# A change to a kernel

A Trainium2 kernel in raw Bass. Each change is traced through the code before it is run; then its result is given, and at the end why.

## The inputs

From the reference program:

~~~python
kernel_name = 'mk_flamingo_gated_d2_seqx_r4_308b7f'
~~~

The reference program's inputs, by name, type and shape:

~~~text
x: float32 [4, 512, 512]
ctx_1024: float32 [4, 512, 256]
fside_BxSx2_0: float32 [4, 512, 2]
g_xattn: float32 [2]
g_ffn: float32 [2]
L0_xattn_in_proj_w: float32 [512, 256]
L0_xattn_conv_w: float32 [512, 1, 4]
L0_xattn_conv_b: float32 [512]
L0_xattn_x_proj_w: float32 [48, 512]
L0_xattn_dt_proj_w: float32 [512, 16]
L0_xattn_dt_proj_b: float32 [512]
L0_xattn_A_log: float32 [512, 16]
L0_xattn_D: float32 [512]
L0_ffn_gate_w: float32 [512, 16]
L0_ffn_expert_bias: float32 [16]
L0_ffn_shared_gate_w: float32 [512, 256]
L0_ffn_shared_up_w: float32 [512, 256]
L0_ffn_shared_down_w: float32 [256, 512]
L0_ffn_experts_gate_up: float32 [16, 512, 512]
L0_ffn_experts_down: float32 [16, 256, 512]
L1_xattn_Wq: float32 [512, 512]
L1_xattn_Wkv: float32 [256, 1024]
L1_xattn_Wout: float32 [512, 512]
L1_xattn_bout: float32 [512]
L1_ffn_w1: float32 [2048, 512]
L1_ffn_w2: float32 [512, 2048]
~~~

## The kernel

This version passes the check below. Parts that the changes do not touch are left out, as marked.

~~~python
from contextlib import ExitStack
import numpy as np
import concourse.bass as bass
from concourse import mybir
F32 = mybir.dt.float32
BF16 = mybir.dt.bfloat16
I32 = mybir.dt.int32
U32 = mybir.dt.uint32
U8 = mybir.dt.uint8
ALU = mybir.AluOpType
ACT = mybir.ActivationFunctionType
AX = mybir.AxisListType
P = 128
B, L, D = 4, 512, 512
# ... lines 15 to 17 left out
TB = L // P
KD = D // P
KC = DC // P
E4 = D // P
NS = 16
R = 16
EPS = 1e-5
# ... lines 25 to 39 stand in the diff
        def sem(name):
            return ctx.enter_context(nc.semaphore("m_" + name))
        ctxT = sb("ctxT", [P, 2, KC, L])
        w_in = sb("w_in", [P, KC, D])
        w_xp = sb("w_xp", [P, E4, RX])
        w_dt = sb("w_dt", [R, D])
        conv_w = sb("conv_w", [P, E4, 4])
        conv_b = sb("conv_b", [P, E4])
        dt_b = sb("dt_b", [P, E4])
        negA = sb("negA", [P, G8 * PAIRS])
# ... lines 50 to 56 left out
        conv = sb("conv", [P, E4, L])
        u = sb("u", [P, E4, L])
        xdbl = sb("xdbl", [RX, L])
        ee = sb("ee", [P, 2, L])
# ... lines 61 to 67 stand in the diff
        dt2 = sb("dt2", [P, G8, L])
        C2 = sb("C2", [P, RC, L])
        dA = sb("dA", [P, RA, L])
        hs = sb("hs", [P, RH, 2, L])
        gate = sb("gate", [P, TB, L])
        ty = sb("ty", [P, E4, L])
        py = [ctx.enter_context(nc.psum_tensor(f"m_y{i}", [P, L], F32)) for i in range(E4)]
# ... lines 75 to 81 stand in the diff
        s_cst = sem("c_stored")
        s_d2 = [sem(f"dt_doubled{i}") for i in range(E4)]
        s_ln = sem("ln_steps")
        s_sd = sem("ln_std")
# ... lines 86 to 95 left out
        s_btc = sem("b_turned_copied")
        s_dtp = sem("dt_product")
        s_abs = sem("dt_abs")
        s_rel = sem("dt_relu")
        s_e = sem("exp_neg_abs")
        s_l = sem("ln1p")
        s_q = sem("series_steps")
        s_dt = sem("dt_ready")
        s_dtu = sem("dtu_ready")
# ... lines 105 to 110 stand in the diff
        s_hc = sem("output_terms")
        s_y = sem("summed")
        s_y0 = sem("sum_started")
        s_g = sem("gated")
        s_t = sem("y_turned")
        s_add = sem("added")
        block = ctx.enter_context(nc.Block())
        def where(J):
            return J // SLOTS, J % SLOTS // E4, J % E4
        def bank(p, et):
            return first[et] if p == 0 else pm
        @block.sync
        def _(sp):
            def load_ctx(p):
                if p >= 2:
# ... lines 126 to 140 stand in the diff
            def store_c(p):
                sp.wait_ge(s_xdc, p + 1)
                sp.dma_start(c_dram[p], xdbl[C0:C0 + NS, :]).then_inc(s_cst, 16)
                sp.wait_ge(s_cst, 16 * (p + 1))
            def load_c(N):
                p, q = N // PAIRS, N % PAIRS
                if N >= RC:
                    sp.wait_ge(s_hc, E4 * (N - RC + 1))
                for i in range(2):
                    sp.dma_start(C2[64 * i:64 * i + 64, N % RC],
                                 c_dram[p:p + 1, 2 * q + i, :].partition_broadcast(64)).then_inc(s_c[N % RC], 16)
            def double(p, et):
                sp.wait_ge(s_dt, E4 * p + et + 1)
                if p >= 1:
                    sp.wait_ge(s_dA, 2 * (SLOTS * p - E4 + et + 1))
# ... lines 156 to 160 left out
            for N in range(RC):
                load_c(N)
            for et in range(E4):
                double(0, et)
            for b in range(B):
                if b + 2 < B:
                    load_ctx(b + 2)
                for q in range(RC, PAIRS):
                    load_c(b * PAIRS + q)
                if b + 1 < B:
                    store_c(b + 1)
                    N = (b + 1) * PAIRS
                    load_c(N)
                    load_c(N + 1)
                    double(b + 1, 0)
                    double(b + 1, 1)
                    load_c(N + 2)
# ... lines 178 to 190 stand in the diff
                pool.tensor_tensor(hs[:, J % RH], hs[:, J % RH],
# ... lines 192 to 199 stand in the diff
                    act.wait_ge(s_dtu, E4 * p)
                    act.wait_ge(s_xd, p)
                for et in range(E4):
                    act.wait_ge(s_cv, 4 * (E4 * p + et + 1))
                    act.activation(u[:, et], conv[:, et], ACT.Silu, bias=conv_b[:, et:et + 1]).then_inc(s_u, 1)
            def gates(b):
# ... lines 206 to 209 left out
                for t in range(TB):
                    n = b * TB + t
                    act.activation(gate[:, t], x_sb[:, n], ACT.Silu, scale=rstd[:, n:n + 1],
                                   bias=nmr[:, n:n + 1]).then_inc(s_gate, 1)
            def copy_xdbl(p):
# ... lines 215 to 217 left out
                    act.wait_ge(s_dtp, E4 * p)
                    act.wait_ge(s_bt, p)
                act.activation(xdbl[:], (py[0] if p == 0 else pm)[0:RX, :], ACT.Copy).then_inc(s_xdc, 1)
# ... lines 221 to 227 stand in the diff
                m = E4 * p + et
# ... lines 229 to 234 stand in the diff
                z = bank(p, et)
# ... lines 236 to 248 stand in the diff
                p, n, tb = N // PAIRS, N % PAIRS * 2 + k // TB, k % TB
# ... lines 250 to 262 stand in the diff
                if q == 0:
                    act.wait_ge(s_d2[et], 64 * (b + 1))
                for h in range(2):
                    j, g = 2 * J + h, 2 * et + h
                    if j >= RA:
                        act.wait_ge(s_scan, j - RA + 1)
                    act.activation(dA[:, j % RA], dt2[:, g], ACT.Exp,
                                   scale=negA[:, g * PAIRS + q:g * PAIRS + q + 1]).then_inc(s_dA, 1)
            silu(0)
            act.preload_act_table_set("natural_log_exp_and_others")
            copy_xdbl(0)
            copy_b(0)
            for et in range(E4):
# ... lines 276 to 283 stand in the diff
            for J in range(LAST):
                b, s, N, et = J // SLOTS, J % SLOTS, J // E4, J % E4
                p = b + 1
# ... lines 287 to 293 stand in the diff
                if s == 5:
                    if p < B:
                        silu(p)
                    gates(b)
                    act.preload_act_table_set("natural_log_exp_and_others")
                if p < B:
                    if s == 8:
# ... lines 301 to 312 stand in the diff
                dve.tensor_scalar(diagD[:, et], ident[:], Dcol[:, et:et + 1], None, ALU.mult).then_inc(s_diag, 1)
            def convolve(p, et):
                m = E4 * p + et
                z = bank(p, et)
# ... lines 317 to 354 stand in the diff
                dve.wait_ge(s_dbu, j + 1)
                if J >= RH and h == 0:
                    dve.wait_ge(s_y, J - RH + 1)
                dve.tensor_tensor_scan(hs[:, J % RH, h], dA[:, j % RA], pd[j % RD][:], 0.0, ALU.mult, ALU.add)\
                    .then_inc(s_scan, 1)
            def gate_sum(b, et):
                dve.wait_ge(s_gate, TB * b + et + 1)
                dve.wait_ge(s_y, SLOTS * (b + 1) - E4 + et + 1)
# ... lines 363 to 365 left out
            def add(b, et):
                dve.wait_ge(s_t, E4 * b + et + 1)
                xv = x_sb[:, b * TB:(b + 1) * TB, et * P:(et + 1) * P]
                dve.scalar_tensor_tensor(xv, (first[et] if b == B - 1 else pm)[:].rearrange("p (t c) -> p t c", t=TB),
                                         tg[:, 0:1], xv, ALU.mult, ALU.add).then_inc(s_add, 1)
            def variances():
                dve.wait_ge(s_xld, 16)
                for t in range(NT):
                    dve.bn_stats(stats[:, t], x_sb[:, t]).then_inc(s_ln, 1)
# ... lines 375 to 378 left out
                dve.tensor_scalar(rstd[:], mv[:, :, 1], EPS, None, ALU.add).then_inc(s_ln, 1)
            def ln_columns():
                dve.wait_ge(s_sd, 1)
# ... lines 382 to 394 stand in the diff
                scan(J, 0)
                scan(J, 1)
                if b >= 1 and s < E4:
                    gate_sum(b - 1, s)
                if p < B and 1 <= s <= E4:
# ... lines 400 to 416 stand in the diff
                if p == 1 and et == 0:
                    pe.wait_ge(s_dttc, 1)
                if p >= 1 and et >= 1:
                    pe.wait_ge(s_cv, 4 * (E4 * p + et))
                if p >= 3 and et == 0:
                    pe.wait_ge(s_add, E4 * (p - 2))
                for k in range(KC):
                    last = pe.matmul(bank(p, et)[:], w_in[:, k, et * P:(et + 1) * P], ctxT[:, p % 2, k],
# ... lines 425 to 430 stand in the diff
                        pe.wait_ge(s_cv, 4 * E4 * (p + 1))
                    last = pe.matmul((py[0] if p == 0 else pm)[0:RX, :], w_xp[:, et], u[:, et], start=(et == 0),
                                     stop=(et == E4 - 1), skip_group_check=True)
# ... lines 434 to 439 stand in the diff
                                        xdbl[:, t * P:(t + 1) * P], ident[0:RX, 0:RX])
                last.then_inc(s_bt, 1)
            def dt_product(p, et):
                if p == 0:
                    pe.wait_ge(s_cv, 4 * (et + 1))
# ... lines 445 to 469 stand in the diff
                    last = pe.transpose(pd[j % RD][:, t * P:(t + 1) * P], dBuT[:, N % 2, t, g], ident[:])
                last.then_inc(s_dbu, 1)
            def sums(J):
                b, q, et = where(J)
# ... lines 474 to 478 left out
                pe.wait_ge(s_hc, J + 1)
                for h in range(2):
                    last = pe.matmul(py[et][64 * h:64 * h + 64, :], fold[:], hs[:, J % RH, h], start=False, stop=True,
                                     skip_group_check=True, tile_position=(0, 64 * h))
                last.then_inc(s_y, 1)
            def turn(b, et):
                pe.wait_ge(s_g, E4 * b + et + 1)
                if b < B - 1:
                    if et == 0 and b + 2 < B:
                        pe.wait_ge(s_dttc, E4 * (b + 3))
                    if et >= 1:
                        pe.wait_ge(s_add, E4 * b + et)
                z = first[et] if b == B - 1 else pm
                if b == B - 1 and et == 0:
                    pe.wait_ge(s_add, E4 * b)
                for t in range(TB):
                    last = pe.transpose(z[:, t * P:(t + 1) * P], ty[:, et, t * P:(t + 1) * P], ident[:])
                last.then_inc(s_t, 1)
# ... lines 497 to 500 left out
            for et in range(E4):
                dt_product(0, et)
            for et in range(E4):
                turn_dtu(0, et)
            pe.wait_ge(s_diag, E4)
            pe.wait_ge(s_dttc, E4)
            turn_inputs(0, 0)
            turn_inputs(0, 1)
            for J in range(LAST):
                b, s = J // SLOTS, J % SLOTS
                p = b + 1
                if J + 1 < LAST:
                    turn_inputs(J + 1, 0)
                if J >= 2:
                    sums(J - 2)
                if J + 1 < LAST:
                    turn_inputs(J + 1, 1)
                if p < B:
                    if s < E4:
                        project(p, s)
                    if s == 6:
                        project_u(p, (0, 1))
                    if s == 7:
# ... lines 524 to 535 stand in the diff
            for et in range(E4):
                turn(B - 1, et)
NE = 16
F = 256
KF = F // P
ST = 2 * NT + NE - 1
RING = 4
def moe(nc, x_sb, ident, tg, a, xg_dram, yg_dram, s_zero, v_dram):
    with ExitStack() as ctx:
        def sb(name, shape, dt=F32):
            return ctx.enter_context(nc.sbuf_tensor("e_" + name, shape, dt))
        def sem(name):
            return ctx.enter_context(nc.semaphore("e_" + name))
# ... lines 549 to 555 left out
        bias = sb("bias", [P, NE])
# ... lines 557 to 600 left out
        s_w = sem("weights_loaded")
# ... lines 602 to 632 left out
        block = ctx.enter_context(nc.Block())
        @block.sync
        def _(sp):
            sp.dma_start(w_gate[:], a["gate_w"].rearrange("(k p) e -> p k e", p=P)).then_inc(s_w, 16)
            sp.dma_start(bias[:], a["ex_bias"].partition_broadcast(P)).then_inc(s_w, 16)
            sp.dma_start(iota[:], a["iota"].partition_broadcast(P)).then_inc(s_w, 16)
# ... lines 639 to 647 left out
            def ready(r, turn):
                sp.wait_ge(s_wl[r], turn * 32)
# ... lines 650 to 673 left out
        def _(pool):
            pool.wait_ge(s_slot, 1)
            pool.wait_ge(s_zero, 32)
# ... lines 677 to 704 left out
        def _(act):
# ... lines 706 to 720 left out
            def tile(j, par, more=True):
                act.wait_ge(s_xt, NT + 1 + j)
                act.wait_ge(s_gu, NT + j - 1)
                act.activation(xgT[:, par], pxt[par][:], ACT.Copy).then_inc(s_xtc, 1)
# ... lines 725 to 744 left out
            for t in range(NT):
# ... lines 746 to 748 left out
                act.activation(va[:, t % 2, :, 0:HD], pxt[t % 2][:].rearrange("p k c -> p (k c)")
                               .rearrange("p (h d) -> p h d", h=NH), ACT.Copy).then_inc(s_vc, 1)
        @block.vector
        def _(dve):
            for t in range(NT):
                dve.bn_stats(stats[:, t], x_sb[:, t]).then_inc(s_ln, 1)
# ... lines 755 to 758 left out
            dve.tensor_scalar(rstd[:], mv[:, :, 1], EPS, None, ALU.add).then_inc(s_ln, 1)
# ... lines 760 to 804 left out
            dve.tensor_scalar(ends[:], cnt[:, 1], float(NT), None, ALU.add).then_inc(s_ej, 1)
# ... lines 806 to 861 left out
            for t in range(NT):
                dve.wait_ge(s_gat[t % 2], 32 * (t // 2 + 1))
                for k in range(2):
                    if k == 1:
                        dve.wait_ge(s_cmb, 2 * t + 1)
                    dve.scalar_tensor_tensor(x_sb[:, t], yk[:, t % 2, k], wk[:, k, t:t + 1], x_sb[:, t],
                                             ALU.mult, ALU.add).then_inc(s_cmb, 1)
# ... lines 869 to 875 left out
        def _(pe):
# ... lines 877 to 893 left out
            def turn(n, par):
                pe.wait_ge(s_hm, n + 1)
                if not (isinstance(n, int) and n < 2):
                    pe.wait_ge(s_htc, n)
                for k in range(KF):
                    last = pe.transpose(pht[:, 2 * par + k], hm[:, par, k * P:(k + 1) * P], ident[:])
                last.then_inc(s_ht, 1)
# ... lines 901 to 980 left out
def attention_inputs(nc, x_sb, ident, a, qk_dram):
    ITEMS = 2 * KD
    N = B * ITEMS
    with ExitStack() as ctx:
        def sb(name, shape, dt=F32):
            return ctx.enter_context(nc.sbuf_tensor("q_" + name, shape, dt))
        def sem(name):
            return ctx.enter_context(nc.semaphore("q_" + name))
# ... lines 989 to 1008 left out
        parts = sb("parts", [P, 4, 3, L], BF16)
# ... lines 1010 to 1013 left out
        s_w = sem("weights_loaded")
# ... lines 1015 to 1035 left out
        block = ctx.enter_context(nc.Block())
# ... lines 1037 to 1039 left out
        def _(sp):
            sp.dma_start(posT[:], a["posT"]).then_inc(s_w0, 16)
            sp.dma_start(freq[:], a["freq"]).then_inc(s_w0, 16)
            sp.dma_start(swap[:], a["swap"]).then_inc(s_w0, 16)
            sp.dma_start(sign[:], a["sign"]).then_inc(s_w0, 16)
            sp.dma_start(ctxT[:], a["ctxT"].rearrange("(k p) t -> p k t", p=P)).then_inc(s_w, 16)
            sp.dma_start(wk[:], a["wkv"][:, 0:D].rearrange("(k p) e -> p k e", p=P)).then_inc(s_w, 16)
            sp.dma_start(wq[:], a["wq"].rearrange("(k p) e -> p k e", p=P)).then_inc(s_w, 16)
            def store(i, m):
                n = i * ITEMS + m
                sp.wait_ge(s_p3, n + 1)
                dst = qk_dram[m % 2, :, bass.ds(i, 1), m // 2].rearrange("a o p t -> p (a o) t")
                sp.dma_start(dst, parts[:, m % 4]).then_inc(s_ps[m % 4], 16)
            with sp.Fori(0, B) as i:
                for m in range(ITEMS):
                    store(i, m)
            for r in range(4):
                sp.wait_ge(s_ps[r], 16 * N // 4)
# ... lines 1058 to 1072 left out
        def _(pool):
            def steps(i, m):
                if it := at(i, m, 2):
                    n, r = it[0] * ITEMS + it[1], it[1] % 4
                    pool.wait_ge(s_p1, n + 1)
                    if late(n, 4):
                        pool.wait_ge(s_p3, n - 3)
                    pool.tensor_tensor(r1[:, r], qr[:, r], parts[:, r, 0], ALU.subtract).then_inc(s_r1, 1)
                if it := at(i, m, 3):
                    n, r = it[0] * ITEMS + it[1], it[1] % 4
                    pool.wait_ge(s_p2, n + 1)
                    pool.tensor_tensor(parts[:, r, 2], r1[:, r], parts[:, r, 1], ALU.subtract).then_inc(s_p3, 1)
            run(pool, steps, 3)
        @block.scalar
        def _(act):
# ... lines 1088 to 1124 left out
        def _(dve):
# ... lines 1126 to 1173 left out
        def _(pe):
# ... lines 1175 to 1211 left out
def attention(nc, ident, identb, a, qk_dram, v_dram, m_dram, at_dram, wo, bo, w1, s_last):
    RG = 4
    with ExitStack() as ctx:
        def sb(name, shape, dt=F32):
            return ctx.enter_context(nc.sbuf_tensor("a_" + name, shape, dt))
        def sem(name):
            return ctx.enter_context(nc.semaphore("a_" + name))
# ... lines 1219 to 1249 left out
        s_e = sem("exps")
# ... lines 1251 to 1258 left out
        block = ctx.enter_context(nc.Block())
# ... lines 1260 to 1274 left out
        def _(sp):
# ... lines 1276 to 1312 left out
            sp.dma_start(bo[:], a["bo"].partition_broadcast(P)).then_inc(s_last, 16)
# ... lines 1314 to 1316 left out
        def _(pool):
            pool.memset(ks[KR:P, :, :, :], 1.0).then_inc(s_one, 1)
            pool.wait_ge(s_one, 3)
            pool.memset(ones[:], 1.0).then_inc(s_one, 1)
            pool.wait_ge(s_one, 4)
            def repeat(i, r):
                g = no(i, r)
                pool.wait_ge(s_r, g + 1)
                if after(i, r, 2):
                    pool.wait_ge(s_w, g - 1)
                pool.tensor_tensor(rw[:, r % 2], rd[:, r % 2].unsqueeze(3).broadcast_to([P, TB, G4, 32]),
                                   ones[:].rearrange("p (t h c) -> p t h c", t=TB, h=G4), ALU.mult).then_inc(s_rw, 1)
            def step(i, r):
                g, r2 = no(i, r), r % 2
                repeat(i, r)
                pool.wait_ge(s_a, g + 1)
                for j in range(G4):
                    dst = at_dram.rearrange("b (h d) t -> (b h) d t", d=HD)[bass.ds(g * G4 + j, 1)]
                    pool.dma_start(dst.rearrange("o d t -> (o d) t"), an[32 * j:32 * j + HD, r2])\
                        .then_inc(s_o[r2], 16)
            run(pool, step)
            for r2 in range(2):
                pool.wait_ge(s_o[r2], 64 * NG // 2)
        @block.scalar
        def _(act):
            def copy_max(i, r):
# ... lines 1343 to 1346 left out
                act.activation(mT[:, r % 2], pmt[0:3 * G4 * TB], ACT.Copy).then_inc(s_mc, 1)
            def exps(i, r, h):
                g = no(i, r)
                for kt in range(TB):
# ... lines 1351 to 1353 left out
                    act.activation(pr[:, r % 2, h, kt], pst[kt % 2][:], ACT.Exp).then_inc(s_e, 1)
            def copy_values(i, r):
# ... lines 1356 to 1360 left out
                act.activation(aT[:, r % 2], ppv[:], ACT.Copy).then_inc(s_pc, 1)
# ... lines 1362 to 1373 left out
        def _(dve):
# ... lines 1375 to 1427 left out
        def _(pe):
# ... lines 1429 to 1440 left out
            def turn(i, r):
                g = no(i, r)
                pe.wait_ge(s_n, g * 4 + 4)
                if after(i, r, 1):
                    pe.wait_ge(s_mc, g)
                if after(i, r, 4):
                    pe.wait_ge(s_a, g - 3)
                pe.transpose(pmt, m3[:, r % 2].rearrange("p a c -> p (a c)"), identb[:]).then_inc(s_mt, 1)
            def by_key(i, r, h, kt):
# ... lines 1450 to 1452 left out
                if h >= 1 or kt >= 2 or after(i, r, 1):
                    pe.wait_ge(s_e, g * 16 + (h * TB + kt - 1))
                pe.matmul(pst[kt % 2][:], ks[0:KM, ring, h, kt * P:(kt + 1) * P], qs[0:KM, ring, h],
                          start=True, stop=True).then_inc(s_t, 1)
            def values(i, r, kt):
                g, ring = no(i, r), r % RG
                if kt == 0:
                    pe.wait_ge(s_lv[ring], (i + r // RG) * 16 + 16)
                    pe.wait_ge(s_e, g * 16 + 16)
                    if after(i, r, 1):
                        pe.wait_ge(s_pc, g)
                for h in range(G4):
                    last = pe.matmul(ppv[32 * h:32 * h + VW], va[:, ring, kt, h * VW:(h + 1) * VW],
                                     pr[:, r % 2, h, kt], start=(kt == 0), stop=(kt == TB - 1),
                                     tile_position=(0, 32 * h))
                if kt == TB - 1:
                    last.then_inc(s_pv, 1)
# ... lines 1470 to 1515 left out
def attention_out_and_ffn(nc, x_sb, ident, identb, tg, a, wo, bo, w1, s_w, at_dram, out):
    with ExitStack() as ctx:
        def sb(name, shape, dt=F32):
            return ctx.enter_context(nc.sbuf_tensor("f_" + name, shape, dt))
        def sem(name):
            return ctx.enter_context(nc.semaphore("f_" + name))
# ... lines 1522 to 1560 left out
        s_q = sem("weight_rounding")
# ... lines 1562 to 1580 left out
        s_x = sem("x_ready")
# ... lines 1582 to 1584 left out
        block = ctx.enter_context(nc.Block())
# ... lines 1586 to 1598 left out
        def _(sp):
            for b in range(2):
                sp.dma_start(at[:, b], at_dram[b].rearrange("(k p) t -> p k t", p=P)).then_inc(s_at[b], 16)
            sp.dma_start(w2[:], a["w2T"].rearrange("(k p) e -> p k e", p=P)).then_inc(s_w2, 16)
            for b in range(2, B):
                sp.wait_ge(s_po, TB * (b - 1))
                sp.dma_start(at[:, b % 2], at_dram[b].rearrange("(k p) t -> p k t", p=P)).then_inc(s_at[b % 2], 16)
            with sp.Fori(0, NT) as t:
                sp.wait_ge(s_x, t + 1)
                sp.dma_start(out.rearrange("(t p) d -> t p d", p=P)[bass.ds(t, 1)].rearrange("o p d -> (o p) d"),
                             x_sb[:, bass.ds(t, 1), :].rearrange("p o d -> p (o d)")).then_inc(s_o, 16)
            sp.wait_ge(s_o, 16 * NT)
        @block.gpsimd
        def _(pool):
            pool.memset(ones[:], 1.0).then_inc(s_c, 1)
            pool.memset(magic[:, 0:1], MAGIC).then_inc(s_c, 1)
            pool.memset(magic[:, 1:2], -MAGIC).then_inc(s_c, 1)
            pool.wait_ge(s_k, 1)
            for t in range(NT):
                pool.tensor_tensor(x_sb[:, t], x_sb[:, t], bo[:], ALU.add).then_inc(s_xb, 1)
        @block.scalar
        def _(act):
# ... lines 1621 to 1628 left out
            for n, (w, wq) in enumerate(((w1, w1q), (w2, w2q))):
                act.activation(w[:], w[:], ACT.Identity, scale=rms[:, n:n + 1], bias=magic[:, 0:1]).then_inc(s_q, 1)
                act.wait_ge(s_q, 2 * n + 1)
                act.activation(wq[:], w[:], ACT.Sign, bias=magic[:, 1:2]).then_inc(s_q, 1)
# ... lines 1633 to 1636 left out
            def scale(b):
# ... lines 1638 to 1641 left out
            def copy_x(b):
                for t in range(b * TB, (b + 1) * TB):
                    act.wait_ge(s_xt, t + 1)
                    act.activation(xqT[:, :, t * P:(t + 1) * P],
                                   pht[:, KH // 2 * (t % 2):KH // 2 * (t % 2) + KD], ACT.Copy).then_inc(s_xtc, 1)
# ... lines 1647 to 1656 left out
            def step(i, r):
                t, v, u = i * 2 + r, i * 2 + (r - 1), i * 2 + (r - 2)
                if has(i, r, 2):
# ... lines 1660 to 1662 left out
                    act.activation(hqT[:, r], pht[:], ACT.Copy).then_inc(s_htc, 1)
# ... lines 1664 to 1667 left out
                if has(i, r, 0):
                    for c in range(2):
# ... lines 1670 to 1673 left out
                        act.activation(h[:, r, c * 2 * L:(c + 1) * 2 * L], pup[c][:].rearrange("p a l -> p (a l)"),
                                       ACT.Gelu, scale=c1r[:, r:r + 1]).then_inc(s_h, 1)
            run(act, step, 2)
        @block.vector
        def _(dve):
            dve.wait_ge(s_w, 48)
            dve.tensor_scalar(bo[:], bo[:], tg[:, 0:1], None, ALU.mult).then_inc(s_k, 1)
            dve.memset(am[:, NT:NT + 2], 1.0)
            def add(t):
                dve.wait_ge(s_po, t + 1)
                dve.wait_ge(s_xb, t + 1)
                dve.scalar_tensor_tensor(x_sb[:, t], pdn[t % 2][:], tg[:, 0:1], x_sb[:, t], ALU.mult, ALU.add)\
                    .then_inc(s_xa, 1)
            def weight_rms():
# ... lines 1688 to 1693 left out
                dve.tensor_scalar(back[:, 1:2], back[:, 1:2], tg[:, 1:2], None, ALU.mult).then_inc(s_k, 1)
            def variance(b):
                tiles = range(b * TB, (b + 1) * TB)
                dve.wait_ge(s_xa, (b + 1) * TB)
                for t in tiles:
                    dve.bn_stats(stats[:, t], x_sb[:, t]).then_inc(s_ln, 1)
# ... lines 1700 to 1704 left out
                dve.tensor_scalar(rstd[:, cols], mv[:, cols, 1], EPS, None, ALU.add).then_inc(s_ln, 1)
# ... lines 1706 to 1744 left out
            def step(i, r):
# ... lines 1746 to 1754 left out
                if has(i, r, 2):
                    dve.wait_ge(s_dn, u + 1)
                    xt = x_sb[:, bass.ds(u, 1), :].rearrange("p o d -> p (o d)")
                    dve.scalar_tensor_tensor(xt, pdn[r][:], c2[:, r], xt, ALU.mult, ALU.add).then_inc(s_x, 1)
                if has(i, r, 0):
# ... lines 1760 to 1772 left out
                    if has(i, r, 2):
                        dve.wait_ge(s_x, t - 1)
# ... lines 1775 to 1777 left out
        def _(pe):
# ... lines 1779 to 1793 left out
            for t in range(NT):
# ... lines 1795 to 1797 left out
                for k in range(KD):
                    last = pe.transpose(pht[:, KH // 2 * (t % 2) + k], xq[:, t, k * P:(k + 1) * P], identb[:])
                last.then_inc(s_xt, 1)
            pe.wait_ge(s_xtc, NT)
            def step(i, r):
                t, u = i * 2 + r, i * 2 + (r - 2)
                if has(i, r, 2):
# ... lines 1805 to 1807 left out
                    for k in range(KH):
                        last = pe.transpose(pht[:, k], hq[:, r, k * P:(k + 1) * P], identb[:])
# ... lines 1810 to 1820 left out
                if has(i, r, 2):
                    pe.wait_ge(s_htc, u + 1)
                    if has(i, r, 4):
                        pe.wait_ge(s_x, u - 1)
# ... lines 1825 to 1828 left out
def build(nc, a, out):
    def dram(name, shape, dt=F32):
        return nc.dram_tensor(name, shape, dt, kind="Internal").ap()
    c_dram = dram("c_dram", (B, NS, L))
    xg_dram = dram("xg_dram", (ST, P, D))
# ... lines 1834 to 1838 left out
    with ExitStack() as ctx:
        x_sb = ctx.enter_context(nc.sbuf_tensor("x_sb", [P, NT, D], F32))
        ident = ctx.enter_context(nc.sbuf_tensor("ident_sb", [P, P], F32))
# ... lines 1842 to 1864 stand in the diff
            @block.gpsimd
            def _(pool):
                pool.sem_clear(range(s_zero.num + 1, mark.num))
        attention_inputs(nc, x_sb, ident, a, qk_dram)
# ... lines 1869 to 1871 left out
        s_last = ctx.enter_context(nc.semaphore("last_weights_loaded"))
        attention(nc, ident, identb, a, qk_dram, v_dram, m_dram, at_dram, wo, bo, w1, s_last)
        attention_out_and_ffn(nc, x_sb, ident, identb, tg[:, 1:4:2], a, wo, bo, w1, s_last, at_dram, out)
def laid_out(z):
    def cols(v):
        return v.reshape(E4, P).T
    def spaced(v):
        w = np.zeros((D, 96), np.float32)
        w[:, 0:16], w[:, 32:48], w[:, 64:80] = v[:, 0:16], v[:, 16:32], v[:, 32:48]
        return w
    return {
# ... lines 1883 to 1885 left out
        "g_xattn": z["g_xattn"],
        "g_ffn": z["g_ffn"],
        "in_wT": z["L0_xattn_in_proj_w"].T,
        "conv_w": z["L0_xattn_conv_w"],
        "conv_b": cols(z["L0_xattn_conv_b"]),
        "xp_wT": spaced(z["L0_xattn_x_proj_w"].T),
        "dt_wT": z["L0_xattn_dt_proj_w"].T,
        "dt_b": cols(z["L0_xattn_dt_proj_b"]),
# ... lines 1894 to 1909 left out
def constants():
# ... lines 1911 to 1914 left out
    freq = np.zeros((2, P), np.float32)
# ... lines 1916 to 1942 left out
~~~

## The check

Each version is built for the chip and then run in the instruction-level simulator with its race detector on. The run must end, and the outputs must be finite and agree with the reference within bounds. A version can fail by a data race, a semaphore race, a deadlock, NaN or inf, wrong values, a read of memory that it has not written, or a refusal by the build. The simulator fills memory that was never written with NaN and refuses most reads of bytes that still belong to an earlier tile. The race detector takes semaphore waits and drains, with what follows from them, as order. Queue order serves between TensorE's matmuls and transposes, except in the row-tile case below; on another engine it does not order a compute instruction's write after an earlier compute instruction's read, whatever the distance. It also counts as data races, when nothing orders them, two engines on one PSUM bank and 32-partition quadrant, reads included; two matmuls from different row tiles of one tiling mode into one bank and quadrant; and two Pool instructions in which different Q7 cores both read or both write the same 16 partitions, the cores being counted from each operand's start partition. A wait on an engine's compute instruction covers its earlier compute instructions. Most reads of SBUF or PSUM bytes last written under another tensor's name are refused, padding included.

## Change 1, to the kernel above

~~~diff
--- before.py
+++ after.py
@@ -25,15 +25,19 @@
 LN_VAR = 2 * NT + 1
 LN_RSTD = 2 * NT + 2
 LN_READY = 2 * NT + 3
-def mamba(nc, x_sb, ident, tg, a, c_dram, xg_dram, zeros, s_zero):
+def mamba(nc, x_sb, ident, identb, tg, a, c_dram, xg_dram, zeros, s_zero):
     G8 = 2 * E4
     PAIRS = NS // 2
     SLOTS = PAIRS * E4
     LAST = B * SLOTS
     RH, RA, RC, RD = 3, 6, 4, 3
     R0, B0, C0, RX = 0, 32, 64, 96
-    ON_ACT = {0: (0, 1), 1: (2, 3), 2: (4, 5), 3: (6, 7)}
-    NA = sum(len(v) for v in ON_ACT.values())
+    ON_ACT = {0: (0, 1), 1: (2, 3), 2: (4, 5), 3: (6,)}
+    ON_POOL = {2: (7,)}
+    def by_act(N):
+        return 3 + 7 * N
+    def by_pool(N):
+        return 2 + N
     with ExitStack() as ctx:
         def sb(name, shape, dt=F32):
             return ctx.enter_context(nc.sbuf_tensor("m_" + name, shape, dt))
@@ -61,7 +65,6 @@
         ll = sb("ll", [P, 2, L])
         small = sb("small", [P, 2, L], U8)
         dt = sb("dt", [P, E4, L])
-        dtu = sb("dtu", [P, 2, L])
         dtuT = sb("dtuT", [P, 2, TB, D])
         BT = sb("BT", [P, 2, TB, NS])
         dBuT = sb("dBuT", [P, 2, TB, G8, P])
@@ -75,7 +78,10 @@
         pd = [ctx.enter_context(nc.psum_tensor(f"m_d{i}", [P, L], F32)) for i in range(RD)]
         pm = ctx.enter_context(nc.psum_tensor("m_misc", [P, L], F32))
         first = [pm] + pd
-        s_wld = sem("weights_loaded")
+        s_win = sem("w_in_loaded")
+        s_wld = sem("constants_loaded")
+        s_wa = sem("weights_loaded")
+        s_z0 = sem("zeros_ready")
         s_xld = sem("x_loaded")
         s_ctx = [sem(f"ctx_loaded{i}") for i in range(2)]
         s_c = [sem(f"c_loaded{i}") for i in range(RC)]
@@ -105,6 +111,8 @@
         s_dtt = sem("dtu_turned")
         s_dttc = sem("dtu_turned_copied")
         s_sa = sem("inputs_scaled_act")
+        s_sp = sem("inputs_scaled_pool")
+        s_sv = sem("inputs_scaled_dve")
         s_dA = sem("decay_ready")
         s_dbu = sem("input_ready")
         s_scan = sem("scanned")
@@ -126,15 +134,13 @@
                     sp.wait_ge(s_xin, E4 * (p - 1))
                 sp.dma_start(ctxT[:, p % 2], a["ctxT"][:, p * L:(p + 1) * L].rearrange("(k p) l -> p k l", p=P))\
                     .then_inc(s_ctx[p % 2], 16)
-            sp.dma_start(w_in[:], a["in_wT"].rearrange("(k p) e -> p k e", p=P)).then_inc(s_wld, 16)
+            sp.dma_start(w_in[:], a["in_wT"].rearrange("(k p) e -> p k e", p=P)).then_inc(s_win, 16)
             load_ctx(0)
-            sp.dma_start(conv_w[:], a["conv_w"].rearrange("(t p) o k -> p t (o k)", p=P)).then_inc(s_wld, 16)
-            sp.dma_start(conv_b[:], a["conv_b"]).then_inc(s_wld, 16)
-            sp.dma_start(w_xp[:], a["xp_wT"].rearrange("(k p) e -> p k e", p=P)).then_inc(s_wld, 16)
-            sp.dma_start(w_dt[:], a["dt_wT"]).then_inc(s_wld, 16)
-            sp.dma_start(dt_b[:], a["dt_b"]).then_inc(s_wld, 16)
+            sp.dma_start(ident[:], a["ident"]).then_inc(s_wld, 16)
             sp.dma_start(negA[:], a["A2"]).then_inc(s_wld, 16)
             sp.dma_start(Dcol[:], a["Dv"]).then_inc(s_wld, 16)
+            sp.dma_start(tg[:, 0:2], a["g_xattn"].partition_broadcast(P)).then_inc(s_wld, 16)
+            sp.dma_start(tg[:, 2:4], a["g_ffn"].partition_broadcast(P)).then_inc(s_wld, 16)
             sp.dma_start(fold[:], a["fold"]).then_inc(s_wld, 16)
             load_ctx(1)
             sp.dma_start(x_sb[:], a["x"].rearrange("(t p) d -> p t d", p=P)).then_inc(s_xld, 16)
@@ -178,13 +184,46 @@
                     double(b + 1, 2)
                     double(b + 1, 3)
                     load_c(N + 3)
+            sp.wait_ge(s_z0, 1)
             for c in range(2):
                 sp.dma_start(xg_dram.rearrange("j p d -> p j d")[:, :, c * D // 2:(c + 1) * D // 2],
                              zeros[:].unsqueeze(1).broadcast_to([P, ST, D // 2])).then_inc(s_zero, 16)
         @block.gpsimd
         def _(pool):
+            pool.memset(zeros[:], 0.0).then_inc(s_z0, 1)
+            def scale_input(N, k):
+                p, n, tb = N // PAIRS, N % PAIRS * 2 + k // TB, k % TB
+                pool.tensor_scalar(dBuT[:, N % 2, tb].rearrange("p g (i c) -> p g i c", i=2)[:, :, k // TB, :],
+                                   dtuT[:, p % 2, tb].rearrange("p (g c) -> p g c", g=G8),
+                                   BT[:, p % 2, tb, n:n + 1], None, ALU.mult).then_inc(s_sp, 1)
+            def scale_inputs(N, parts):
+                pool.wait_ge(s_dttc, E4 * (N // PAIRS + 1))
+                pool.wait_ge(s_btc, N // PAIRS + 1)
+                if N >= 2:
+                    pool.wait_ge(s_dbu, 2 * E4 * (N - 1))
+                for k in parts:
+                    scale_input(N, k)
+            def add_relu(p, et):
+                m = E4 * p + et
+                pool.wait_ge(s_q, 6 * m + 6)
+                pool.wait_ge(s_rel, m + 1)
+                pool.tensor_tensor(dt[:, et], dt[:, et], ll[:, et % 2], ALU.add).then_inc(s_dt, 1)
+            def times_u(p, et):
+                m = E4 * p + et
+                pool.wait_ge(s_dt, m + 1)
+                pool.tensor_tensor(conv[:, et], dt[:, et], u[:, et], ALU.mult).then_inc(s_dtu, 1)
+            for et in range(E4):
+                add_relu(0, et)
+                times_u(0, et)
+            scale_inputs(0, (6, 7))
             for J in range(LAST):
-                N, et = J // E4, J % E4
+                N, et, s, p = J // E4, J % E4, J % SLOTS, J // SLOTS + 1
+                if N + 1 < B * PAIRS and et in ON_POOL:
+                    scale_inputs(N + 1, ON_POOL[et])
+                if p < B and s in (14, 17, 20, 23):
+                    add_relu(p, (s - 14) // 3)
+                if p < B and s in (15, 18, 21, 24):
+                    times_u(p, (s - 15) // 3)
                 if et == 0:
                     pool.wait_ge(s_c[N % RC], 32 * (N // RC + 1))
                 pool.wait_ge(s_scan, 2 * J + 2)
@@ -192,8 +231,16 @@
                                    C2[:, N % RC].unsqueeze(1).broadcast_to([P, 2, L]), ALU.mult).then_inc(s_hc, 1)
         @block.scalar
         def _(act):
-            act.wait_ge(s_wld, 16 * 9)
+            act.dma_start(conv_w[:], a["conv_w"].rearrange("(t p) o k -> p t (o k)", p=P)).then_inc(s_wa, 16)
+            act.dma_start(conv_b[:], a["conv_b"]).then_inc(s_wa, 16)
+            act.dma_start(w_xp[:], a["xp_wT"].rearrange("(k p) e -> p k e", p=P)).then_inc(s_wa, 16)
+            act.dma_start(w_dt[:], a["dt_wT"]).then_inc(s_wa, 16)
+            act.dma_start(dt_b[:], a["dt_b"]).then_inc(s_wa, 16)
+            act.wait_ge(s_wld, 16 * 6)
+            act.activation(tg[:], tg[:], ACT.Tanh)
+            act.activation(identb[:], ident[:], ACT.Copy)
             act.activation(negA[:], negA[:], ACT.Exp).then_inc(s_negA0, 1)
+            act.wait_ge(s_wa, 16 * 5)
             def silu(p):
                 if p >= 1:
                     act.wait_ge(s_y0, E4 * p)
@@ -221,7 +268,8 @@
             def copy_b(p):
                 act.wait_ge(s_bt, p + 1)
                 if p >= 2:
-                    act.wait_ge(s_sa, NA * PAIRS * (p - 1))
+                    act.wait_ge(s_sp, by_pool(PAIRS * (p - 1) - 1))
+                    act.wait_ge(s_sa, by_act(PAIRS * (p - 1) - 1))
                 src = (py[1] if p == 0 else pm)[:, 0:TB * RX].rearrange("p (t e) -> p t e", t=TB)
                 act.activation(BT[:, p % 2], src[:, :, B0:B0 + NS], ACT.Copy).then_inc(s_btc, 1)
             def logs(p, et):
@@ -229,6 +277,7 @@
                 act.wait_ge(s_dtp, m + 1)
                 if m >= 2:
                     act.wait_ge(s_dt, m - 1)
+                    act.wait_ge(s_e, m - 1)
                 if p >= 1:
                     act.wait_ge(s_d2[et], 64 * p)
                     act.wait_ge(s_dtu, m - E4 + 1)
@@ -236,13 +285,15 @@
                 act.activation(ee[:, et % 2], z[:], ACT.Abs, bias=dt_b[:, et:et + 1]).then_inc(s_abs, 1)
                 act.activation(dt[:, et], z[:], ACT.Relu, bias=dt_b[:, et:et + 1]).then_inc(s_rel, 1)
                 act.wait_ge(s_abs, m + 1)
-                act.activation(ee[:, et % 2], ee[:, et % 2], ACT.Exp, scale=-1.0).then_inc(s_e, 1)
+                act.wait_ge(s_rel, m + 1)
+                act.activation(z[:], ee[:, et % 2], ACT.Exp, scale=-1.0).then_inc(s_e, 1)
                 act.wait_ge(s_e, m + 1)
-                act.activation(ll[:, et % 2], ee[:, et % 2], ACT.Ln, bias=1.0).then_inc(s_l, 1)
+                act.activation(ll[:, et % 2], z[:], ACT.Ln, bias=1.0).then_inc(s_l, 1)
             def copy_dtu(p, et):
                 act.wait_ge(s_dtt, E4 * p + et + 1)
                 if p >= 2 and et == 0:
-                    act.wait_ge(s_sa, NA * PAIRS * (p - 1))
+                    act.wait_ge(s_sp, by_pool(PAIRS * (p - 1) - 1))
+                    act.wait_ge(s_sa, by_act(PAIRS * (p - 1) - 1))
                 act.activation(dtuT[:, p % 2, :, et * P:(et + 1) * P],
                                bank(p, et)[:].rearrange("p (t c) -> p t c", t=TB), ACT.Copy).then_inc(s_dttc, 1)
             def scale_input(N, k):
@@ -250,13 +301,13 @@
                 act.activation(dBuT[:, N % 2, tb].rearrange("p g (i c) -> p g i c", i=2)[:, :, k // TB, :],
                                dtuT[:, p % 2, tb].rearrange("p (g c) -> p g c", g=G8),
                                ACT.Copy, scale=BT[:, p % 2, tb, n:n + 1]).then_inc(s_sa, 1)
-            def scale_inputs(N, et):
-                for k in ON_ACT.get(et, ()):
-                    if k == 0:
-                        act.wait_ge(s_dttc, E4 * (N // PAIRS + 1))
-                        act.wait_ge(s_btc, N // PAIRS + 1)
-                        if N >= 2:
-                            act.wait_ge(s_dbu, 2 * E4 * (N - 1))
+            def scale_inputs(N, parts):
+                if 0 in parts:
+                    act.wait_ge(s_dttc, E4 * (N // PAIRS + 1))
+                    act.wait_ge(s_btc, N // PAIRS + 1)
+                    if N >= 2:
+                        act.wait_ge(s_dbu, 2 * E4 * (N - 1))
+                for k in parts:
                     scale_input(N, k)
             def decays(J):
                 b, q, et = where(J)
@@ -276,8 +327,7 @@
                 logs(0, et)
             for et in range(E4):
                 copy_dtu(0, et)
-            for et in range(E4):
-                scale_inputs(0, et)
+            scale_inputs(0, (0, 1, 2))
             act.wait_ge(s_negA, 1)
             decays(0)
             decays(1)
@@ -287,7 +337,7 @@
                 if J + 2 < LAST:
                     decays(J + 2)
                 if N + 1 < B * PAIRS:
-                    scale_inputs(N + 1, et)
+                    scale_inputs(N + 1, ON_ACT[et])
                 if s == 4 and b == 0:
                     act.wait_ge(s_ln, LN_VAR)
                     act.activation(rstd[:], rstd[:], ACT.Sqrt).then_inc(s_sd, 1)
@@ -301,12 +351,13 @@
                         copy_xdbl(p)
                     if s == 10:
                         copy_b(p)
-                    if 12 <= s < 16:
-                        logs(p, s - 12)
-                    if s in (16, 18, 20, 22):
-                        copy_dtu(p, (s - 16) // 2)
+                    if s in (11, 14, 17, 20):
+                        logs(p, (s - 11) // 3)
+                    if 23 <= s < 27:
+                        copy_dtu(p, s - 23)
         @block.vector
         def _(dve):
+            dve.wait_ge(s_wld, 16 * 6)
             dve.wait_ge(s_negA0, 1)
             dve.tensor_scalar(negA[:], negA[:], -1.0, None, ALU.mult).then_inc(s_negA, 1)
             for et in range(E4):
@@ -317,38 +368,34 @@
                 dve.wait_ge(s_xin, m + 1)
                 if p >= 1:
                     dve.wait_ge(s_u, E4 * p)
-                    dve.wait_ge(s_q, 6 * E4 * p)
+                    dve.wait_ge(s_dtt, m - E4 + 1)
                 dve.tensor_scalar(conv[:, et], z[:], conv_w[:, et, 3:4], None, ALU.mult).then_inc(s_cv, 1)
                 for k in range(1, 4):
                     dve.wait_ge(s_cv, 4 * m + k)
                     dve.scalar_tensor_tensor(conv[:, et, k:L], z[:, 0:L - k], conv_w[:, et, 3 - k:4 - k],
                                              conv[:, et, k:L], ALU.mult, ALU.add).then_inc(s_cv, 1)
             def series_first(p, et):
-                m, r = E4 * p + et, et % 2
-                q = conv[:, et]
+                m, q, e = E4 * p + et, conv[:, et], bank(p, et)
                 dve.wait_ge(s_e, m + 1)
                 dve.wait_ge(s_u, E4 * (p + 1))
-                dve.tensor_scalar(q, ee[:, r], -0.25, None, ALU.mult).then_inc(s_q, 1)
-                dve.tensor_scalar(small[:, r], ee[:, r], 1.0 / 32, None, ALU.is_lt).then_inc(s_q, 1)
+                dve.tensor_scalar(q, e[:], -0.25, None, ALU.mult).then_inc(s_q, 1)
+                dve.tensor_scalar(small[:, et % 2], e[:], 1.0 / 32, None, ALU.is_lt).then_inc(s_q, 1)
                 dve.wait_ge(s_q, 6 * m + 1)
-                dve.scalar_tensor_tensor(q, q, 1.0 / 3, ee[:, r], ALU.add, ALU.mult).then_inc(s_q, 1)
+                dve.scalar_tensor_tensor(q, q, 1.0 / 3, e[:], ALU.add, ALU.mult).then_inc(s_q, 1)
+            def series_last(p, et):
+                m, q, e = E4 * p + et, conv[:, et], bank(p, et)
                 dve.wait_ge(s_q, 6 * m + 3)
-                dve.scalar_tensor_tensor(q, q, -0.5, ee[:, r], ALU.add, ALU.mult).then_inc(s_q, 1)
-            def series_last(p, et):
-                m, r = E4 * p + et, et % 2
-                q = conv[:, et]
+                dve.scalar_tensor_tensor(q, q, -0.5, e[:], ALU.add, ALU.mult).then_inc(s_q, 1)
                 dve.wait_ge(s_q, 6 * m + 4)
-                dve.scalar_tensor_tensor(q, q, 1.0, ee[:, r], ALU.add, ALU.mult).then_inc(s_q, 1)
+                dve.wait_ge(s_l, m + 1)
+                dve.scalar_tensor_tensor(e[:], q, 1.0, e[:], ALU.add, ALU.mult).then_inc(s_q, 1)
                 dve.wait_ge(s_q, 6 * m + 5)
-                dve.wait_ge(s_l, m + 1)
-                dve.copy_predicated(ll[:, r], small[:, r], q).then_inc(s_q, 1)
-                dve.wait_ge(s_q, 6 * m + 6)
-                dve.wait_ge(s_rel, m + 1)
-                dve.tensor_tensor(dt[:, et], dt[:, et], ll[:, r], ALU.add).then_inc(s_dt, 1)
-                dve.wait_ge(s_dt, m + 1)
-                if m >= 2:
-                    dve.wait_ge(s_dtt, m - 1)
-                dve.tensor_tensor(dtu[:, r], dt[:, et], u[:, et], ALU.mult).then_inc(s_dtu, 1)
+                dve.copy_predicated(ll[:, et % 2], small[:, et % 2], e[:]).then_inc(s_q, 1)
+            def scale_input(N, k):
+                p, n, tb = N // PAIRS, N % PAIRS * 2 + k // TB, k % TB
+                dve.tensor_scalar(dBuT[:, N % 2, tb].rearrange("p g (i c) -> p g i c", i=2)[:, :, k // TB, :],
+                                  dtuT[:, p % 2, tb].rearrange("p (g c) -> p g c", g=G8),
+                                  BT[:, p % 2, tb, n:n + 1], None, ALU.mult).then_inc(s_sv, 1)
             def scan(J, h):
                 j = 2 * J + h
                 dve.wait_ge(s_dA, j + 1)
@@ -382,13 +429,17 @@
                 dve.reciprocal(rstd[:], rstd[:]).then_inc(s_ln, 1)
                 dve.wait_ge(s_ln, LN_RSTD)
                 dve.scalar_tensor_tensor(nmr[:], mv[:, :, 0], -1.0, rstd[:], ALU.mult, ALU.mult).then_inc(s_ln, 1)
-            dve.wait_ge(s_wld, 16 * 9)
+            dve.wait_ge(s_wa, 16 * 5)
             for et in range(E4):
                 convolve(0, et)
             variances()
             for et in range(E4):
                 series_first(0, et)
                 series_last(0, et)
+            dve.wait_ge(s_dttc, E4)
+            dve.wait_ge(s_btc, 1)
+            for k in (3, 4, 5):
+                scale_input(0, k)
             for J in range(LAST):
                 b, s = J // SLOTS, J % SLOTS
                 p = b + 1
@@ -400,17 +451,19 @@
                     convolve(p, s - 1)
                 if b == 0 and s == 4:
                     ln_columns()
-                if p < B and 13 <= s <= 20:
-                    (series_last if s % 2 == 0 else series_first)(p, (s - 13) // 2)
-                if b >= 1 and 24 <= s < 28:
-                    add(b - 1, s - 24)
+                if p < B and s in (12, 15, 18, 21):
+                    series_first(p, (s - 12) // 3)
+                if p < B and s in (13, 16, 19, 22):
+                    series_last(p, (s - 13) // 3)
+                if b >= 1 and 27 <= s < 31:
+                    add(b - 1, s - 27)
             for et in range(E4):
                 gate_sum(B - 1, et)
             for et in range(E4):
                 add(B - 1, et)
         @block.tensor
         def _(pe):
-            pe.wait_ge(s_wld, 16 * 9)
+            pe.wait_ge(s_win, 16)
             def project(p, et):
                 if et == 0:
                     pe.wait_ge(s_ctx[p % 2], 16 * (p // 2 + 1))
@@ -425,6 +478,8 @@
                                      start=(k == 0), stop=(k == KC - 1))
                 last.then_inc(s_xin, 1)
             def project_u(p, parts):
+                if p == 0:
+                    pe.wait_ge(s_wa, 16 * 5)
                 for et in parts:
                     pe.wait_ge(s_u, E4 * p + et + 1)
                     if et == 0 and p >= 1:
@@ -434,6 +489,8 @@
                 if et == E4 - 1:
                     last.then_inc(s_xd, 1)
             def turn_b(p):
+                if p == 0:
+                    pe.wait_ge(s_wld, 16 * 6)
                 pe.wait_ge(s_xdc, p + 1)
                 for t in range(TB):
                     last = pe.transpose((py[1] if p == 0 else pm)[:, t * RX:(t + 1) * RX],
@@ -445,25 +502,28 @@
                 elif et == 0:
                     pe.wait_ge(s_btc, p + 1)
                 else:
-                    pe.wait_ge(s_rel, E4 * p + et)
+                    pe.wait_ge(s_q, 6 * (E4 * p + et))
                 pe.matmul(bank(p, et)[:], w_dt[:, et * P:(et + 1) * P], xdbl[R0:R0 + R, :], start=True,
                           stop=True).then_inc(s_dtp, 1)
             def turn_dtu(p, et):
                 pe.wait_ge(s_dtu, E4 * p + et + 1)
                 if p == 0:
-                    pe.wait_ge(s_rel, et + 1)
+                    pe.wait_ge(s_q, 6 * (et + 1))
                 elif et == 0:
-                    pe.wait_ge(s_rel, E4 * (p + 1))
+                    pe.wait_ge(s_q, 6 * E4 * (p + 1))
                 else:
                     pe.wait_ge(s_dttc, E4 * p + et)
                 for t in range(TB):
-                    last = pe.transpose(bank(p, et)[:, t * P:(t + 1) * P], dtu[:, et % 2, t * P:(t + 1) * P], ident[:])
+                    last = pe.transpose(bank(p, et)[:, t * P:(t + 1) * P], conv[:, et, t * P:(t + 1) * P], ident[:])
                 last.then_inc(s_dtt, 1)
             def turn_inputs(J, h):
                 N, et = J // E4, J % E4
                 j, g = 2 * J + h, 2 * et + h
                 if et == 0 and h == 0:
-                    pe.wait_ge(s_sa, NA * (N + 1))
+                    pe.wait_ge(s_sa, by_act(N))
+                    pe.wait_ge(s_sp, by_pool(N))
+                    if N == 0:
+                        pe.wait_ge(s_sv, 3)
                 if j >= RD:
                     pe.wait_ge(s_scan, j - RD + 1)
                 for t in range(TB):
@@ -524,12 +584,12 @@
                         project_u(p, (2, 3))
                     if s == 9:
                         turn_b(p)
-                    if 11 <= s < 15:
-                        dt_product(p, s - 11)
-                    if s in (15, 17, 19, 21):
-                        turn_dtu(p, (s - 15) // 2)
-                if b >= 1 and 23 <= s < 27:
-                    turn(b - 1, s - 23)
+                    if s in (10, 13, 16, 19):
+                        dt_product(p, (s - 10) // 3)
+                    if 22 <= s < 26:
+                        turn_dtu(p, s - 22)
+                if b >= 1 and 26 <= s < 30:
+                    turn(b - 1, s - 26)
             sums(LAST - 2)
             sums(LAST - 1)
             pe.wait_ge(s_scan, 2 * LAST)
@@ -1842,23 +1902,8 @@
         identb = ctx.enter_context(nc.sbuf_tensor("identb_sb", [P, P], BF16))
         tg = ctx.enter_context(nc.sbuf_tensor("tg_sb", [P, 4], F32))
         zeros = ctx.enter_context(nc.sbuf_tensor("zeros_sb", [P, D // 2], F32))
-        s_x = ctx.enter_context(nc.semaphore("gates_loaded"))
         s_zero = ctx.enter_context(nc.semaphore("slots_zeroed"))
-        with nc.Block() as block:
-            @block.gpsimd
-            def _(pool):
-                pool.memset(zeros[:], 0.0)
-            @block.sync
-            def _(sp):
-                sp.dma_start(tg[:, 0:2], a["g_xattn"].partition_broadcast(P)).then_inc(s_x, 16)
-                sp.dma_start(tg[:, 2:4], a["g_ffn"].partition_broadcast(P)).then_inc(s_x, 16)
-                sp.dma_start(ident[:], a["ident"]).then_inc(s_x, 16)
-            @block.scalar
-            def _(act):
-                act.wait_ge(s_x, 48)
-                act.activation(tg[:], tg[:], ACT.Tanh)
-                act.activation(identb[:], ident[:], ACT.Copy)
-        mamba(nc, x_sb, ident, tg[:, 0:1], a, c_dram, xg_dram, zeros, s_zero)
+        mamba(nc, x_sb, ident, identb, tg, a, c_dram, xg_dram, zeros, s_zero)
         moe(nc, x_sb, ident, tg[:, 2:3], a, xg_dram, yg_dram, s_zero, v_dram)
         mark = ctx.enter_context(nc.semaphore("first_after_moe"))
         with nc.Block() as block:
~~~

### Trace

1. Hunks in order.
- Signature gains `identb`; `ON_ACT` drops part 7, `ON_POOL` takes it; `by_act(N) = 3 + 7N`, `by_pool(N) = 2 + N`.
- `dtu` removed; new semaphores `s_win`, `s_wa`, `s_z0`, `s_sp`, `s_sv`.
- SP loads: `w_in` on `s_win`; `ident`, `negA`, `Dcol`, `tg` twice, `fold` on `s_wld`; zero stores wait `s_z0`.
- Pool: `zeros` memset, `scale_input`, `add_relu` (`dt`, `ll`), `times_u` (writes `conv`).
- ACT: five DMAs on `s_wa`; Tanh on `tg`, copy to `identb`; `copy_b` and `copy_dtu` waits; `logs` writes Exp into bank `z`; new slots.
- DVE: `convolve` waits `s_dtt`; series reads and writes `z`; `scale_input` parts 3 to 5; new slots.
- PE: split load waits; `dt_product`, `turn_dtu` wait `s_q`; `turn_dtu` reads `conv`; `turn_inputs` waits three semaphores; new slots.
- `build`: prologue block removed, `tg` passed whole.

2. Load counts. `s_wld`: six DMAs, waits at 96. `s_wa`: five DMAs, waits at 80. Both are full totals. PE reads `w_xp` after `s_wa`, `ident` after `s_wld` in `turn_b(0)`; `w_dt` and `fold` are read later than those waits. ACT reads `conv_b` after its `s_wa` wait; DVE reads `conv_w` after its own. The ACT DMAs are plain, same dtype. Closed.

3. The removed block ordered Tanh on `tg` and the `identb` copy. Is `tg` final before `add` reads `tg[:, 0:1]`? Tanh precedes the `negA` Exp on ACT, and `dve.wait_ge(s_negA0, 1)` covers ACT's earlier compute instructions. `diagD` reads `ident` after DVE's `s_wld` wait. `zeros` is read after `sp.wait_ge(s_z0, 1)`. `identb` is read in later blocks only.

4. Scaling counts. N = 0: ACT 3, DVE 3, Pool 2, eight parts. N ≥ 1: ACT 2+2+2+1 = 7, Pool 1. `by_act(1) = 10`, `by_pool(1) = 3`; last N = 31: 220 and 33, both reached. DVE's parts wait `s_dttc` 4 and `s_btc` 1. `copy_b(2)` waits N = 7 on both engines, the last reader of `BT[:, 0]`; DVE's reads at N = 0 follow through `s_sv`, `s_dbu` and ACT's wait at N = 2. Parts write disjoint halves of `dBuT`; all operands are SBUF from partition 0.

5. Overwrite of `dBuT[:, N % 2]`: Pool waits `s_dbu ≥ 8(N − 1)`, all turns of N − 2. For N = 2 at J = 6: 8, from PE's `turn_inputs(3, 1)` at J = 2. ACT's part 0 wait covers its later parts. No cycle: PE's `turn_inputs(8, 0)` at J = 7 needs Pool's J = 6.

6. Bank `z` inside `logs`. Abs and Relu read `z`; the Exp write waits `s_abs` and `s_rel` at m + 1. Ln reads `z` after `act.wait_ge(s_e, m + 1)`. The rewrite of `ee[:, et % 2]` waits `s_e ≥ m − 1`, the Exp of m − 2. The rewrite of `ll` waits `s_dt ≥ m − 1`, Pool's `add_relu(m − 2)`.

7. Who else touches `z` while Ln reads it? ACT: `act.activation(ll[:, et % 2], z[:], ACT.Ln, bias=1.0).then_inc(s_l, 1)`, released by `s_e ≥ m + 1`. DVE `series_first`: waits `s_e ≥ m + 1` and `s_u`, then `dve.tensor_scalar(q, e[:], -0.25, None, ALU.mult)` with `e = bank(p, et)`, the same tensor. For p = 0, et = 0: `z = first[0] = pm`, [128, 512] fp32, one whole bank on all four quadrants. The wait is `s_e ≥ 1` on both engines; `s_u ≥ 4` comes from `silu(0)`, which precedes `logs`. `variances()` before it waits on `s_xld` and DVE steps; lines 375 to 378 are left out. The only `s_l` wait is in `series_last`, after four DVE reads of `e` (three in `series_first`, one in `series_last`). Ln itself waits on nothing from DVE. So ACT's read and DVE's reads of one bank have no order in either direction. The Trainium skill, page "PSUM — Partial Sum Buffer", states that a ScalarE read with a VectorE read on one bank and quadrant collides, and the check counts such a pair as a data race, reads included. The earlier code shared `ee` in SBUF, where two reads were harmless. This follows to a failure at `logs(0, 0)`, and recurs for every m up to 15.

8. Could the build refuse earlier? PSUM writes are fp32. `scalar_tensor_tensor(q, q, c, e[:])`, the in-place write to `e`, and `copy_predicated(ll, small, e)` each take one PSUM tensor input. Pool operands `dt`, `ll`, `u`, `conv`, `dtuT`, `BT`, `dBuT` are all SBUF. SBUF shrinks by `dtu`; five semaphores are added, one removed. No printed line breaks an operand rule.

9. Could a deadlock come before step 7? Prologue: `logs(0, 0)` needs `s_dtp` 1, which needs `s_cv` 4 and `xdbl`; all earlier. `logs(0, 2)` needs `s_dt` 1, from Pool after `s_q` 6, from DVE after `s_l` 1. `turn_dtu(0, et)` needs `s_dtu`, `s_q`. The chain runs forward.

10. Reuse of `conv[:, et]`. `times_u` writes it after `s_dt ≥ m + 1`, which follows `s_q ≥ 6m + 6`, covering DVE's reads of `q`. `convolve(p, et)` waits `s_dtt ≥ m − 3`, the turn of (p − 1, et). `series_first` overwrites it after `s_u`. Each edge has its wait.

11. `pm` in steady state, p = 1. `dt_product(1, 0)` at s = 10 waits `s_btc` 2 (ACT s = 10). `dt_product(1, 1)` at s = 13 waits `s_q` 30, end of `series_last(1, 0)` at DVE s = 13, which follows `s_l` 5. `turn_dtu(1, 0)` at s = 22 waits `s_q` 48 (DVE s = 22) and `s_dtu` 5 (Pool s = 15). `turn_dtu(1, 3)` at s = 25 needs `s_dtu` 8 (Pool s = 24) and `s_dttc` 7 (ACT s = 25). `turn(0, 0)` at s = 26 waits `s_dttc` at 4(b + 3) = 12 only in terms of its argument b = 0 run during loop b = 1, p = 2: `copy_dtu(2, 3)` at ACT s = 26 gives 12. The slots agree; no cycle appears.

12. Values. `s_q` still counts six per m. The series gives e(1 + e(−0.5 + e(1/3 − 0.25e))) as before, stored in `e`, then predicated into `ll`; `dt` and `dt·u` are unchanged.

13. Weighing. Counts, loads, buffer reuse and operands close. The one fault is step 7: the Ln read on ACT and the `series_first` reads on DVE share a PSUM bank with no ordering wait, first on `pm` in the prologue, and missing on every schedule. The check should report a data race, a PSUM bank conflict.

Verdict before the run: it fails with a data race (chance of passing: 4 in 100).

### Result

The version failed with a data race.

~~~text
PsumBankConflict: PSUM bank conflict (core 0): DVE READ(m_misc) and the earlier Activation READ(m_misc) both use PSUM bank 7, partitions 0-31, and nothing orders them: the earlier instruction is Activation instruction #18 and engine DVE is only synchronized with Activation instructions through #17.
Prior Instruction I-795 : ACT Activation wait:S[m_exp_neg_abs]>=1 out=[dt.float32@m_ll_set:[[1024, 128], [1, 512]]] in=[dt.float32@m_misc_set:[[512, 128], [1, 512]], 1, 1, 0] func=ActivationFunctionType.Ln  update:S[m_ln1p]++1
Current Instruction I-2005 : DVE TensorScalarPtr wait:S[m_u_ready]>=4 out=[dt.float32@m_conv_set:[[2048, 128], [1, 512]]] in=[dt.float32@m_misc_set:[[512, 128], [1, 512]], -0.25] op0=AluOpType.mult reverse0=False op1=AluOpType.bypass reverse1=False apply_transpose=False is_tensor_scalar_addr=False is_scalar_tensor_tensor=False is_tensor_tensor_scan=False negate_second_output=False  update:S[m_series_steps]++1
~~~

## Trying a fix

Step 7 found it. Activation instruction #18 is the Ln of `logs(0, 0)`, released by `S[m_exp_neg_abs]>=1`; I-2005 is the -0.25 multiply of `series_first(0, 0)`. Both read `m_misc`, bank 7. Moving DVE's first read behind `s_l` orders all its later accesses to the bank too, for every m.

~~~diff
--- before.py
+++ after.py
@@ -377,5 +377,5 @@
             def series_first(p, et):
                 m, q, e = E4 * p + et, conv[:, et], bank(p, et)
-                dve.wait_ge(s_e, m + 1)
+                dve.wait_ge(s_l, m + 1)
                 dve.wait_ge(s_u, E4 * (p + 1))
                 dve.tensor_scalar(q, e[:], -0.25, None, ALU.mult).then_inc(s_q, 1)
~~~

`s_l` at m + 1 follows the Exp write and the Ln read of `z`, so no DVE access meets ACT there. ACT's Ln needs nothing from the same m's series, and `logs` stands one slot before `series_first`, so no cycle appears. `dt_product` and `turn_dtu` already wait for the finished series through `s_q`. Counts and space are unchanged. The remaining risk is a fault elsewhere in this large change that the first race hid. Chance of passing: 86 in 100.

The patched version passed the check.

The run confirms that the new wait closes the race; the patched version was not run on a chip. It cures the fault and gives up the overlap of Ln with the first DVE reads of the bank. The `s_l` wait in `series_last` is now redundant. The forecast is too broad on `dt_product`: at p = 0 it waits on `s_cv`, and at p ≥ 1 with et = 0 on `pe.wait_ge(s_btc, p + 1)`.

## Why change 1 failed

The deciding rule is the check's: two engines may not use one PSUM bank and quadrant unordered, reads included. It agrees with the Trainium skill, page "PSUM — Partial Sum Buffer". Before the change the exponential stayed in `ee` in SBUF, where two unordered reads are harmless.

A chip could be harmed too. By that page, overlapping ScalarE and VectorE reads raise `PSUM_COLLISION` (status 1004) and mostly return wrong data. How often they overlap here is not run.

The trace in hindsight. Step 7 decided it, and the message bears it out.

Steps 2 and 9 rested on the left-out start of the PE prologue for the order of `turn_b(0)` before `dt_product` and the reads of `w_dt` and `xdbl`, without saying so. Step 7 noted the left-out lines in `variances()`; the message settles that they give no order to Ln. The recurrence up to m = 15 is not run alone. The trace named no second fault, and the run of the patched version showed none: it differs from the failing one by a single wait. That run bears out the passing claims of steps 2 to 6 and 8 to 12 only as far as the simulator checks them.

To carry over. When an intermediate moves from SBUF into a PSUM bank, list every engine that uses that bank. Two accesses from different engines to one bank and quadrant need an order between them, by a direct wait or through other waits, even when both only read; being released by the same producer semaphore gives none.
